# Pool tail: an early one-row gather from `rows_d` before the expert gathers, and a deeper gather lead (`AHEAD` 6 to 8)

A Trainium2 kernel in raw Bass, reviewed for correctness before it was run.

## The reference

~~~python
import numpy as np
import jax
import jax.numpy as jnp
def _softmax(x, axis=-1):
    return jax.nn.softmax(x, axis=axis)
def _gelu(x):
    return jax.nn.gelu(x, approximate=True)
def _silu(x):
    return jax.nn.silu(x)
def _sigmoid(x):
    return jax.nn.sigmoid(x)
def _layernorm(x, axis=-1, eps=1e-05):
    m = jnp.mean(x, axis=axis, keepdims=True)
    v = jnp.var(x, axis=axis, keepdims=True)
    return (x - m) / jnp.sqrt(v + eps)
def _scatter_add(tgt, idx, src, axis=0):
    return tgt.at[idx].add(src)
def _segment_sum(src, seg, n):
    return jax.ops.segment_sum(src, seg, n)
kernel_name = 'mk_seq_preln_d1_jaxref_r8_3629d3'
def setup_inputs(seed: int=0):
    np.random.seed(seed)
    _w = jnp.asarray
    def _L0_attn_setup():
        import jax, jax.numpy as jnp
        import numpy as np
        D_MODEL = 128
        D_STATE = 16
        D_CONV = 4
        EXPAND = 2
        D_INNER = D_MODEL * EXPAND
        def soft_clamp(x, lo, hi, sharp):
            c = (hi + lo) / 2.0
            r = (hi - lo) / 2.0
            return jnp.tanh((x - c) / (r + 1e-08) * sharp) / sharp * r + c
        key = jax.random.key(seed)
        ks = jax.random.split(key, 9)
        B, L = (2, 128)
        x = jax.random.normal(ks[0], (B, L, D_MODEL), jnp.float32)
        norm_w = jnp.ones((D_MODEL,), jnp.float32)
        W_in = jax.random.normal(ks[1], (2 * D_INNER, D_MODEL), jnp.float32) * 0.02
        conv_w = jax.random.normal(ks[2], (D_INNER, 1, D_CONV), jnp.float32) * 0.02
        conv_b = jnp.zeros((D_INNER,), jnp.float32)
        W_dt = jax.random.normal(ks[3], (D_INNER, D_INNER), jnp.float32) * 0.02
        b_dt = jnp.full((D_INNER,), -2.0, jnp.float32)
        W_B = jax.random.normal(ks[4], (D_STATE, D_INNER), jnp.float32) * 0.02
        W_C = jax.random.normal(ks[5], (D_STATE, D_INNER), jnp.float32) * 0.02
        A_log = jax.random.normal(ks[6], (D_INNER, D_STATE), jnp.float32) * 0.1
        D_param = jnp.full((D_INNER,), 0.1, jnp.float32)
        W_out = jax.random.normal(ks[7], (D_MODEL, D_INNER), jnp.float32) * 0.02
        residual_scale = jnp.asarray(0.3, jnp.float32)
        return dict(x=x, norm_w=norm_w, W_in=W_in, conv_w=conv_w, conv_b=conv_b, W_dt=W_dt, b_dt=b_dt, W_B=W_B, W_C=W_C, A_log=A_log, D_param=D_param, W_out=W_out, residual_scale=residual_scale)
    _L0_attn_in = _L0_attn_setup()
    def _L0_ffn_setup():
        import jax, jax.numpy as jnp
        import numpy as np
        key = jax.random.key(seed)
        k1, k2, k3, k4 = jax.random.split(key, 4)
        B, T, M = (4, 256, 128)
        E, F = (16, 512)
        x = jax.random.normal(k1, (B, T, M), dtype=jnp.float32) * 0.02
        Wg = jax.random.normal(k2, (M, E), dtype=jnp.float32) * 0.02
        w1 = jax.random.normal(k3, (E, M, F), dtype=jnp.float32) * 0.02
        w2 = jax.random.normal(k4, (E, F, M), dtype=jnp.float32) * 0.02
        return {'x': x, 'Wg': Wg, 'w1': w1, 'w2': w2}
    _L0_ffn_in = _L0_ffn_setup()
    _d = {'L0_attn_x': _L0_attn_in['x'], 'L0_attn_norm_w': _L0_attn_in['norm_w'], 'L0_attn_W_in': _L0_attn_in['W_in'], 'L0_attn_conv_w': _L0_attn_in['conv_w'], 'L0_attn_conv_b': _L0_attn_in['conv_b'], 'L0_attn_W_dt': _L0_attn_in['W_dt'], 'L0_attn_b_dt': _L0_attn_in['b_dt'], 'L0_attn_W_B': _L0_attn_in['W_B'], 'L0_attn_W_C': _L0_attn_in['W_C'], 'L0_attn_A_log': _L0_attn_in['A_log'], 'L0_attn_D_param': _L0_attn_in['D_param'], 'L0_attn_W_out': _L0_attn_in['W_out'], 'L0_attn_residual_scale': _L0_attn_in['residual_scale'], 'L0_ffn_Wg': _L0_ffn_in['Wg'], 'L0_ffn_w1': _L0_ffn_in['w1'], 'L0_ffn_w2': _L0_ffn_in['w2']}
    _x0 = _d['L0_attn_x']
    _d['L0_attn_x'] = jax.random.normal(jax.random.fold_in(jax.random.key(seed), 1), (8, 512, 128), dtype=_x0.dtype)
    del _x0
    return _d
def reference(L0_attn_x, L0_attn_norm_w, L0_attn_W_in, L0_attn_conv_w, L0_attn_conv_b, L0_attn_W_dt, L0_attn_b_dt, L0_attn_W_B, L0_attn_W_C, L0_attn_A_log, L0_attn_D_param, L0_attn_W_out, L0_attn_residual_scale, L0_ffn_Wg, L0_ffn_w1, L0_ffn_w2):
    def _L0_attn_ref(x, norm_w, W_in, conv_w, conv_b, W_dt, b_dt, W_B, W_C, A_log, D_param, W_out, residual_scale):
        import jax, jax.numpy as jnp
        import numpy as np
        D_MODEL = 128
        D_STATE = 16
        D_CONV = 4
        EXPAND = 2
        D_INNER = D_MODEL * EXPAND
        def soft_clamp(x, lo, hi, sharp):
            c = (hi + lo) / 2.0
            r = (hi - lo) / 2.0
            return jnp.tanh((x - c) / (r + 1e-08) * sharp) / sharp * r + c
        B, L, _ = x.shape
        var = jnp.mean(x * x, axis=-1, keepdims=True)
        xn = x * jax.lax.rsqrt(var + 1e-06) * norm_w
        proj = xn @ W_in.T
        x_branch, gate = (proj[..., :D_INNER], proj[..., D_INNER:])
        xc = jax.lax.conv_general_dilated(jnp.swapaxes(x_branch, 1, 2), conv_w, (1,), [(D_CONV - 1, 0)], dimension_numbers=('NCH', 'OIH', 'NCH'), feature_group_count=D_INNER)
        xc = xc + conv_b[None, :, None]
        xc = jnp.swapaxes(xc, 1, 2)
        xc = xc * jax.nn.sigmoid(xc)
        dt = soft_clamp(jax.nn.softplus(xc @ W_dt.T + b_dt), 0.001, 0.1, 0.5)
        Bp = xc @ W_B.T
        Cp = xc @ W_C.T
        A = -jnp.exp(soft_clamp(A_log, -5.0, 5.0, 0.5))
        dt_A = soft_clamp(dt[..., None] * A[None, None], -8.0, 8.0, 0.5)
        dA = jnp.exp(dt_A)
        dB = dt[..., None] * Bp[:, :, None, :]
        h0 = jnp.zeros((B, D_INNER, D_STATE), jnp.float32)
        def step(h, inp):
            dA_t, dB_t, x_t, C_t, t = inp
            h = h * dA_t + dB_t * x_t[:, :, None]
            nrm = jnp.sqrt(jnp.sum(h * h, axis=(1, 2), keepdims=True))
            fac = jnp.minimum(20.0 / (nrm + 1e-08), 1.0)
            h = jnp.where(t % 10 == 0, h * fac, h)
            y = jnp.einsum('bdn,bn->bd', h, C_t) + D_param * x_t
            return (h, y)
        xs = (jnp.swapaxes(dA, 0, 1), jnp.swapaxes(dB, 0, 1), jnp.swapaxes(xc, 0, 1), jnp.swapaxes(Cp, 0, 1), jnp.arange(L))
        _, ys = jax.lax.scan(step, h0, xs)
        x_ssm = jnp.swapaxes(ys, 0, 1)
        x_out = x_ssm * (gate * jax.nn.sigmoid(gate)) @ W_out.T
        scale = jax.nn.sigmoid(residual_scale) * 0.5
        return x + scale * x_out
    def _L0_ffn_ref(x, Wg, w1, w2):
        import jax, jax.numpy as jnp
        import numpy as np
        d = x.shape[-1]
        xr = x.reshape(-1, d)
        S = xr.shape[0]
        E = Wg.shape[1]
        C = (S + E - 1) // E
        gate = jax.nn.softmax(xr @ Wg, axis=-1)
        idx = jnp.argmax(gate, axis=1)
        gates_s = jnp.take_along_axis(gate, idx[:, None], axis=1)[:, 0]
        onehot = jax.nn.one_hot(idx, E, dtype=jnp.int32)
        loc = jnp.sum((jnp.cumsum(onehot, axis=0) - 1) * onehot, axis=1)
        valid = loc < C
        loc_pad = jnp.minimum(loc, C)
        dispatched = jnp.zeros((E, C + 1, d), dtype=x.dtype).at[idx, loc_pad].set(xr)
        dispatched = dispatched[:, :C]
        h = jax.nn.relu(jnp.einsum('ecm,emf->ecf', dispatched, w1))
        expert_out = jnp.einsum('ecf,efm->ecm', h, w2)
        gathered = expert_out[idx, jnp.minimum(loc, C - 1)]
        combined = gathered * (gates_s * valid.astype(x.dtype))[:, None]
        return combined.reshape(x.shape)
    x = L0_attn_x
    x = x + _L0_attn_ref(_layernorm(x, axis=-1), L0_attn_norm_w, L0_attn_W_in, L0_attn_conv_w, L0_attn_conv_b, L0_attn_W_dt, L0_attn_b_dt, L0_attn_W_B, L0_attn_W_C, L0_attn_A_log, L0_attn_D_param, L0_attn_W_out, L0_attn_residual_scale)
    x = x + _L0_ffn_ref(_layernorm(x, axis=-1), L0_ffn_Wg, L0_ffn_w1, L0_ffn_w2)
    return x
_drawn_inputs = setup_inputs
def setup_inputs(seed=0):
    import zlib
    import numpy as np
    out = dict(_drawn_inputs(seed))
    spreads = {'L0_attn_norm_w': (1.0, 0.6),
     'L0_attn_conv_b': (0.0, 0.8),
     'L0_attn_b_dt': (-2.0, 0.6),
     'L0_attn_D_param': (0.10000000149011612, 0.6)}
    factors = {'L0_attn_W_in': 8.0,
     'L0_attn_conv_w': 8.0,
     'L0_attn_W_dt': 8.0,
     'L0_attn_W_B': 8.0,
     'L0_attn_W_C': 8.0,
     'L0_attn_A_log': 8.0,
     'L0_attn_W_out': 8.0,
     'L0_ffn_Wg': 8.0,
     'L0_ffn_w1': 8.0,
     'L0_ffn_w2': 8.0}
    for name, (base, spread) in spreads.items():
        noise = np.random.default_rng([zlib.crc32(name.encode()), seed]).standard_normal(out[name].shape)
        drawn = base * np.exp(spread * noise) if base else spread * noise
        out[name] = jnp.asarray(drawn.astype(out[name].dtype))
    for name, factor in factors.items():
        out[name] = (out[name] * factor).astype(out[name].dtype)
    return out
~~~

## The kernel before

This version passed the check below.

Parts that the change does not touch are left out, as marked.

~~~python
from contextlib import ExitStack
import concourse.bass as bass
from concourse import mybir
ALU = mybir.AluOpType
ACT = mybir.ActivationFunctionType
AX_X = mybir.AxisListType.X
F32 = mybir.dt.float32
BF16 = mybir.dt.bfloat16
I32 = mybir.dt.int32
P = 128
SEG = 10
SLOT = SEG + 1
SPW = 6
HALF = 3
WIN = SPW * SEG
COLS = WIN + 1
TAPS = 4
GRID = WIN + TAPS
RING = 3
LNK = 6
EPS_LN, EPS_RMS = 1e-5, 1e-6
NO_TOKEN = 65536.0
MAX_NORM = 20.0
# ... lines 24 to 27 left out
def mamba_moe(nc, x, norm_w, W_in, conv_w, conv_b, W_dt, b_dt, W_B, W_C, A_log, D_param, W_out,
              residual_scale, Wg, w1, w2, out):
    B, T, DM = x.shape
    DI, NST = A_log.shape
    E, _, F = w1.shape
    H = DI // P
    RH = NST * B
    ROWS = H * RH
    NSEG = (T + SEG - 1) // SEG
    NWIN = (NSEG + SPW - 1) // SPW
    TILES = B * GRID // P
    TOK = B * T
    NT = TOK // P
    CAP = (TOK + E - 1) // E
    FC = F // P
    CT = CAP // P
    assert DM == P and TILES * P == 512 and CAP == 256 and NWIN == 9 and B * SEG * H == 160
    BS = B * SEG
    GRAN = [(0, 82), (82, 128), (128, 210), (210, ROWS)]
    NG = len(GRAN)
    SQROW = 208
    SQC = H * NST + 1
    CP0 = 8
    CGRP = [(0, 6), (6, CP0)]
    NP = NST - CP0
    WHOLE = [0, 1, 2, 3, 4, 5, 6, 7, 15, 16, 17, 18, 19, 20, 30, 31]
    HALVES = [k for k in range(H * NST) if k not in WHOLE]
    PARTS = 3
    BROW = 2 * 32 + 1
    with ExitStack() as ctx:
        def sb(name, shape, dt=F32):
            return ctx.enter_context(nc.sbuf_tensor(name, shape, dt))
        def sem(name):
            return ctx.enter_context(nc.semaphore(name))
        def dram(name, shape):
            return nc.dram_tensor(name, shape, F32, kind="Internal").ap()
# ... lines 64 to 68 left out
        xx_d = dram("xx_d", (NWIN, P, TILES * DM))
        rows_d = dram("rows_d", (TOK, 2 * DM))
        lg_d = dram("lg_d", (TOK, E))
        outr = out.rearrange("b t d -> (b t) d")
        ident = sb("ident", [P, P])
# ... lines 74 to 99 left out
        tri = sb("tri", [P, P])
        iota_i = sb("iota_i", [P, P], I32)
        z = sb("z", [P, H * NST * B * WIN])
        h = sb("h", [P, RING, ROWS * SLOT])
# ... lines 104 to 136 left out
        ps = ctx.enter_context(nc.psum_tensor("ps", [P, 8, 512], F32))
        CBANK = (3, 4)
        YB, PA, PB = 5, 6, 7
        FCOL = H * BS
        NCOL = FCOL + B
        LCOL = NCOL + SQC
# ... lines 143 to 167 left out
        st_b = sem("st_b"); st_c = sem("st_c"); st_b0 = sem("st_b0"); st_xx = sem("st_xx")
        st_x1 = sem("st_x1"); st_lg = sem("st_lg")
        const_pool = sem("const_pool"); const_dve = sem("const_dve"); asc_s = sem("asc_s")
        taps_a = sem("taps_a"); taps_v = sem("taps_v"); wtr_done = sem("wtr_done"); nwh_s = sem("nwh_s")
# ... lines 172 to 179 left out
        ln_step = sem("ln_step"); dt_step = sem("dt_step")
        cs_ready = sem("cs_ready"); cs_split = sem("cs_split"); bsb_ready = sem("bsb_ready"); b0_ready = sem("b0_ready")
        u_done = sem("u_done")
        tanh_done = sem("tanh_done")
        exp_done = sem("exp_done"); bm_done = sem("bm_done"); gscan = sem("gscan")
        sq_done = sem("sq_done"); nrm_done = sem("nrm_done")
        s8_ready = sem("s8_ready"); fac_done = sem("fac_done")
        rec_done = sem("rec_done")
        h0_ready = sem("h0_ready"); cb_done = sem("cb_done"); cm_done = sem("cm_done"); cp_done = sem("cp_done")
        y_done = sem("y_done"); yg_done = sem("yg_done"); pre_done = sem("pre_done")
        last_root = sem("last_root"); h2_last = sem("h2_last"); op_done = sem("op_done"); x1_done = sem("x1_done"); st2_done = sem("st2_done")
        rstd2_done = sem("rstd2_done"); h2_ready = sem("h2_ready"); h2T_done = sem("h2T_done")
        h2T_ready = sem("h2T_ready"); lg_done = sem("lg_done"); lg_ready = sem("lg_ready")
        stat_step = sem("stat_step"); stat2_step = sem("stat2_step")
        N_SMALL = 5
        LAST_SEGS = NSEG - SPW * (NWIN - 1)
        LS = NSEG - 1
        LAST_STEPS = T - SEG * LS
        assert LAST_STEPS == 2
        last_done = sem("last_done"); cp_last = sem("cp_last")
        def steps(S):
            return LAST_STEPS if S == LS else SEG
        def residual(o):
            return (xx, xnb) if o == NWIN - 1 else (xxr, h2b)
        def turned(o):
            return xnT_h2 if o == NWIN - 1 else h2T
        def logits(o):
            return lg_last if o == NWIN - 1 else lgb
        def lg_place(o):
            if o < NWIN - 2:
                return YB, LCOL
            return (PB, CBANK[0])[o - NWIN + 2], 0
        def place_of(S):
            return S // SPW, S % SPW
        xnT_h2 = xnT[:].rearrange("p b t -> p (b t)").rearrange("p (i m) -> p i m", m=P)
        lg_last = thx[:, 1, 0:TILES * E].rearrange("p (i e) -> p i e", e=E)
        rstd_last = lnp[:, 0, :]
        dAf = scr[:]
        hf_ = h[:].rearrange("p r c -> p (r c)")
        NS = E * CT
        def take(area, start, *shape):
            n = 1
            for d in shape:
                n *= d
            flat = area[:, start:start + n]
            names = "abcd"[:len(shape)]
            pat = " ".join(names)
            sizes = {c: d for c, d in zip(names, shape)}
            return (flat if len(shape) == 1 else flat.rearrange(f"p ({pat}) -> p {pat}", **sizes)), start + n
        WR = 4
        AHEAD = 6
        LOK = 8
        o = 0
        xs, o = take(z, o, E, CT, 2 * DM)
        w1s, o = take(z, o, WR, F)
        w2s, o = take(z, o, WR, FC, DM)
        ohlo, o = take(z, o, NT * P // 2)
        ohlo = ohlo.bitcast(BF16).rearrange("p (q l k) -> p q l k", l=P, k=LOK)
        iofull, o = take(z, o, LOK * P // 2)
        iofull = iofull.bitcast(BF16).rearrange("p (l k) -> p l k", k=LOK)
        iot, o = take(z, o, NT * NS // 2)
        iot = iot.bitcast(BF16).rearrange("p (c k) -> p c k", k=NT)
        hTs, o = take(hf_, 0, 2, FC, CAP)
        xTs, o = take(hf_, o, 2, CAP)
        ohhi, o = take(hf_, o, NT * NS // 2)
        ohhi = ohhi.bitcast(BF16).rearrange("p (c k) -> p c k", k=NT)
        idw, o = take(hf_, o, NT * NS)
        idw = idw.bitcast(BF16).rearrange("p (f c k) -> p f c k", f=2, c=NS)
        gtw, o = take(hf_, o, NT * NS * 3 // 2)
        gtw = gtw.bitcast(BF16).rearrange("p (f c k) -> p f c k", f=3, c=NS)
        o = 0
        lga, o = take(dAf, o, NT * E)
        em, o = take(dAf, o, NT * E)
        ex, o = take(dAf, o, NT * E)
        cand, o = take(dAf, o, NT * E)
        def half(o, n):
            t, o = take(dAf, o, n // 2)
            return t.bitcast(BF16), o
        ohe, o = half(o, NT * E)
        eq, o = half(o, NT * E)
        pick, o = half(o, NT * E)
        iomk, o = half(o, NT * E)
        iome, o = half(o, NT * E)
        cum, o = take(dAf, o, NT * E)
        keep, o = take(dAf, o, NT * E)
        mx, o = take(dAf, o, NT)
        im, o = half(o, NT)
        loc, o = take(dAf, o, NT)
        upper, o = take(dAf, o, NT)
        tile_no, o = half(o, NT)
        lo, o = half(o, NT)
        se, o = take(dAf, o, NT)
        gw, o = take(dAf, o, NT)
        part1, o = take(dAf, o, 1)
        place, o = half(o, NT)
        held, o = take(dAf, o, NS)
        gparts, o = take(dAf, o, 3 * NT // 2)
        gparts = gparts.bitcast(BF16).rearrange("p (f k) -> p f k", f=3)
        iol, o = take(dAf, o, P)
        empty, o = take(dAf, o, NS)
        gs, o = take(dAf, o, NS)
        tot = bst[:].rearrange("p i c -> p (i c)")[:, 0:E]
        totp = bst2[:].rearrange("p i c -> p (i c)")[:, 0:E]
        sidx = sb("sidx", [P, NS], I32)
        gidx = sb("gidx", [P, NS], I32)
        PRE, SLOTS, GATES = 0, 6, 7
        ld_lg = sem("ld_lg")
        ld_w1 = [sem(f"ld_w1{k}") for k in range(WR)]
        ld_w2 = [sem(f"ld_w2{k}") for k in range(WR)]
        iol_ready = sem("iol_ready"); full_ready = sem("full_ready")
        gathered = [sem(f"gathered{k}") for k in range(E)]
        scattered = sem("scattered")
        rt = sem("rt"); em_ready = sem("em_ready"); ex_done = sem("ex_done")
        tot_ready = sem("tot_ready"); pre_mm = sem("pre_mm"); pre_read = sem("pre_read")
        hi_ready = sem("hi_ready"); lo_ready = sem("lo_ready"); places_in = sem("places_in")
        gtw_done = sem("gtw_done"); slots_done = sem("slots_done"); gates_done = sem("gates_done")
        gs_ready = sem("gs_ready"); idx_ready = sem("idx_ready")
        xeT_done = sem("xeT_done"); xeT_ready = sem("xeT_ready"); up_done = sem("up_done")
        relu_a = sem("relu_a"); relu_b = sem("relu_b"); down_done = sem("down_done")
        fin_made = sem("fin_made")
        def sp_tail(sp):
            sp.wait_ge(exp_done, NG * NSEG)
            def load_w1(e, k):
                sp.dma_start(w1s[:, k, :], w1[bass.ds(e, 1)].rearrange("o m f -> (o m) f")).then_inc(ld_w1[k], 16)
            def load_w2(e, k):
                sp.dma_start(w2s[:, k], w2[bass.ds(e, 1)].rearrange("o (c p) m -> (o p) c m", p=P)).then_inc(ld_w2[k], 16)
            for e in range(WR):
                load_w1(e, e)
                load_w2(e, e)
            for e in range(E - WR):
                sp.wait_ge(up_done, 2 * (e + 1))
                load_w1(e + WR, e % WR)
                sp.wait_ge(down_done, e + 1)
                load_w2(e + WR, e % WR)
            sp.wait_ge(scattered, 16 * NS)
        def pool_tail(pool):
            def gather(e):
                for t in range(CT):
                    i = CT * e + t
                    pool.indirect_dma_start(xs[:, e, t, :], None, rows_d,
                                            bass.IndirectOffsetOnAxis(ap=gidx[:, i:i + 1], axis=0),
                                            bounds_check=TOK - 1, oob_is_err=False).then_inc(gathered[e], 16)
            def scatter(e):
                for t in range(CT):
                    i = CT * e + t
                    pool.indirect_dma_start(outr, bass.IndirectOffsetOnAxis(ap=sidx[:, i:i + 1], axis=0),
                                            xs[:, e, t, DM:2 * DM], None,
                                            bounds_check=TOK - 1, oob_is_err=False).then_inc(scattered, 16)
            pool.wait_ge(st_x1, 96 * NWIN)
            pool.wait_ge(idx_ready, 1)
            for e in range(AHEAD):
                gather(e)
            pool.wait_ge(idx_ready, 2)
            for e in range(E):
                pool.wait_ge(fin_made, e + 1)
                scatter(e)
                if e + AHEAD < E:
                    gather(e + AHEAD)
        def act_tail(act):
            act.wait_ge(iol_ready, 1)
            act.copy(iofull, iol.unsqueeze(2).to_broadcast([P, P, LOK])).then_inc(full_ready, 1)
            act.wait_ge(em_ready, 1)
            act.activation(ex, em, ACT.Exp).then_inc(ex_done, 1)
            act.wait_ge(hi_ready, 1)
            act.activation(idw[:, 0], ohhi, ACT.Identity, scale=part1).then_inc(hi_ready, 1)
            def turn_in(e, q):
                act.wait_ge(xeT_done, e + 1)
                at_least(act, up_done, 2 * (e - 1))
                act.copy(xTs[:, q, :], ps[:, q, 0:CAP]).then_inc(xeT_ready, 1)
            def relu(e, q):
                act.wait_ge(up_done, 2 * e + 1)
                at_least(act, down_done, e - 1)
                act.activation(hTs[:, q, 0:2].rearrange("p c s -> p (c s)"), ps[:, 2 + 2 * q, :],
                               ACT.Relu).then_inc(relu_a, 1)
            turn_in(0, 0)
            for e in range(1, E):
                turn_in(e, e % 2)
                relu(e - 1, (e - 1) % 2)
            relu(E - 1, (E - 1) % 2)
        def route_step(dve, n):
            def step(ins):
                n[0] += 1
                ins.then_inc(rt, 1)
                dve.wait_ge(rt, n[0])
            return step
        def route_consts(dve, n):
            step = route_step(dve, n)
            dve.tensor_copy(part1, sidx[:, 0:1])
            dve.memset(keep, 1.0)
            dve.tensor_copy(iol, iota_i[:]).then_inc(iol_ready, 1)
            dve.wait_ge(iol_ready, 1)
            step(dve.memset(keep.rearrange("p (e k) -> p e k", k=NT)[:, :, 0], 0.0))
            dve.tensor_scalar(iomk.rearrange("p (k e) -> p k e", e=E), iol[:, 0:E].unsqueeze(1).to_broadcast([P, NT, E]),
                              float(-E), None, ALU.add)
            dve.tensor_scalar(iome.rearrange("p (e k) -> p e k", k=NT), iol[:, 0:E].unsqueeze(2).to_broadcast([P, E, NT]),
                              float(-E), None, ALU.add)
            dve.tensor_copy(place, iol[:, 0:NT])
            step(dve.tensor_scalar(iot, iol[:, 0:NS].unsqueeze(2).to_broadcast([P, NS, NT]), float(-NS), None, ALU.add))
        def dve_tail(dve, n):
            v3 = lambda t: t.rearrange("p (k e) -> p k e", e=E)
# ... lines 380 to 390 left out
            dve.wait_ge(pre_mm, 1)
            dve.tensor_scalar(totp, ps[:, PRE, 0:E], -1.0, None, ALU.add).then_inc(pre_read, 1)
            dve.wait_ge(pre_read, 1)
            step(dve.tensor_tensor(e3(cand), e3(cum), totp.unsqueeze(2).to_broadcast([P, E, NT]), ALU.add))
            step(dve.tensor_tensor(v3(cum).rearrange("p k e -> p e k"), e3(cand), e3(ohe), ALU.mult))
            step(dve.tensor_reduce(loc, v3(cum), AX_X, ALU.add))
            step(dve.tensor_scalar(upper, loc, float(P), None, ALU.is_ge))
            dve.scalar_tensor_tensor(out=tile_no, in0=im, scalar=float(CT), in1=upper, op0=ALU.mult, op1=ALU.add)
            step(dve.scalar_tensor_tensor(out=lo, in0=upper, scalar=float(-P), in1=loc, op0=ALU.mult, op1=ALU.add))
            dve.tensor_tensor(ohhi, iot, tile_no.unsqueeze(1).to_broadcast([P, NS, NT]), ALU.is_equal).then_inc(hi_ready, 1)
# ... lines 401 to 421 left out
            def relu(e, q):
                dve.wait_ge(up_done, 2 * e + 2)
                at_least(dve, down_done, e - 1)
                dve.tensor_scalar(hTs[:, q, 2:4].rearrange("p c s -> p (c s)"), ps[:, 3 + 2 * q, :], 0.0, None,
                                  ALU.max).then_inc(relu_b, 1)
            def take_out(e):
                dve.wait_ge(down_done, e + 1)
                dve.wait_ge(gathered[e], 16 * CT)
                for t in range(CT):
                    kept = xs[:, e, t, DM:2 * DM]
                    ins = dve.scalar_tensor_tensor(out=kept, in0=ps[:, 6 + e % 2, t * P:(t + 1) * P],
                                                   scalar=gs[:, CT * e + t:CT * e + t + 1], in1=kept,
                                                   op0=ALU.mult, op1=ALU.add)
                ins.then_inc(fin_made, 1)
# ... lines 436 to 446 left out
        def pe_tail(pe):
# ... lines 448 to 463 left out
            def turn(e, k):
                pe.wait_ge(gathered[e], 16 * CT)
                at_least(pe, xeT_ready, e - 1)
                for t in range(CT):
                    ins = pe.transpose(ps[:, k, t * P:(t + 1) * P], xs[:, e, t, 0:DM], ident[:])
                ins.then_inc(xeT_done, 1)
            def up(e, k):
# ... lines 471 to 482 left out
            def down(e, k):
# ... lines 484 to 487 left out
                at_least(pe, fin_made, e - 1)
                for t in range(CT):
                    for c in range(FC):
                        ins = pe.matmul(ps[:, 6 + q, t * P:(t + 1) * P], hTs[:, q, c, t * P:(t + 1) * P],
# ... lines 492 to 513 left out
        def _(sp):
# ... lines 515 to 576 left out
            def load_xx(o):
                at_least(sp, st_x1, 96 * o)
                sp.wait_ge(st_xx, 16 * (o + 1))
                sp.dma_start(xxr[:].rearrange("p i m -> p (i m)"), xx_d[o]).then_inc(ld_xx, 16)
            def store_out(o, n):
# ... lines 582 to 585 left out
                res, nrm2 = residual(o)
                for buf, dst, width, c0 in ((nrm2, rows_d, 2 * DM, 0), (res, rows_d, 2 * DM, DM), (res, outr, DM, 0)):
                    for q in range(2):
                        d = dst[bass.ds(WIN * o + q * T, (TILES - 1) * 2 * T + n), c0:c0 + DM]
                        d = bass.AP(tensor=d.tensor, offset=d.offset,
                                    ap=[[width, n], [2 * T * width, TILES], [1, DM]])
                        sp.dma_start(d, buf[q * GRID + 3:q * GRID + 3 + n, :, :]).then_inc(st_x1, 16)
            def store_lg(o, n):
                sp.wait_ge(lg_ready, o + 1)
                for q in range(2):
                    d = lg_d[bass.ds(WIN * o + q * T, (TILES - 1) * 2 * T + n), :]
                    d = bass.AP(tensor=d.tensor, offset=d.offset,
                                ap=[[E, n], [2 * T * E, TILES], [1, E]])
                    sp.dma_start(d, logits(o)[q * GRID + 3:q * GRID + 3 + n, :, :]).then_inc(st_lg, 16)
            store_xx(0)
# ... lines 601 to 614 left out
            load_cd(0)
            for S in range(NSEG):
                w, s = place_of(S)
                if s == 3 and w + 1 < NWIN:
                    load_cq(w + 1)
                if S + 2 < NSEG:
                    spread_b(S + 2)
                if S + 1 < NSEG:
                    spread_cp(S + 1)
                    load_cd(S + 1)
# ... lines 625 to 644 left out
            sp_tail(sp)
            sp.wait_ge(st_x1, 96 * NWIN)
        @block.gpsimd
        def _(pool):
            pool.memset(ident[:], 0.0).then_inc(const_pool, 1)
            pool.wait_ge(const_pool, 1)
            pool.affine_select(out=ident[:], in_=ident[:], compare_op=ALU.not_equal, fill=1.0, base=0,
                               pattern=[[-1, P]], channel_multiplier=1).then_inc(const_pool, 1)
            a1, nmean = lnp[:, 4, :], lnp[:, 5, :]
            def ln_pool(v, part):
# ... lines 655 to 704 left out
                        us.unsqueeze(1).to_broadcast([P, NST, B, SEG]),
                        bb[:, S % RING, :].rearrange("p (n b t) -> p n b t", b=B, t=SEG),
                        ALU.mult).then_inc(bm_done, 1)
            def c_last(S):
                pool.wait_ge(ld_cc[S % RING], 16 * (S // RING + 1))
                pool.wait_ge(gscan, NG * (S + 1))
                if S == LS:
                    pool.wait_ge(last_done, 1)
                n = steps(S)
                m = rows(h, S % RING).rearrange("p (f r) t -> p f r t", f=H)[:, :, CP0 * B:NST * B, 0:n]
                pool.tensor_tensor(m, m, cc4[:, S % RING, :].rearrange("p (r t) -> p r t", t=SEG)[:, :, 0:n]
                                   .unsqueeze(1).to_broadcast([P, H, NP * B, n]),
                                   ALU.mult).then_inc(cp_last if S == LS else cp_done, 1)
            def split_c(v):
                pool.wait_ge(ld_cq, 16 * (v + 1))
                for part in range(1, PARTS):
                    src = cq[:, part - 1]
                    pool.tensor_tensor(cq[:, part], src, upper_half(src), ALU.subtract).then_inc(cs_split, 1)
                    pool.wait_ge(cs_split, 2 * v + part)
            def root(k):
                pool.wait_ge(s8_ready, k + 1)
                pool.tensor_tensor(fac8[:], s8[:], neghalf_e[0:B, 0:1], ALU.pow).then_inc(rec_done, 1)
            def out_pool(o):
                pool.wait_ge(st2_done, o + 1)
                pool.tensor_tensor(ve2[:], mv2[:, :, 1], eps_ln, ALU.add).then_inc(rstd2_done, 1)
                pool.tensor_tensor(nmean2[:], mv2[:, :, 0], minus4[:], ALU.mult).then_inc(rstd2_done, 1)
                pool.wait_ge(rstd2_done, 4 * o + 1)
                pool.tensor_tensor(rstd2[:], ve2[:], neghalf_e[:], ALU.pow).then_inc(rstd2_done, 1)
                pool.wait_ge(rstd2_done, 4 * o + 3)
                pool.tensor_tensor(nbias2[:], nmean2[:], rstd2[:], ALU.mult).then_inc(rstd2_done, 1)
            def root_last():
                pool.wait_ge(st2_done, NWIN)
                pool.wait_ge(xx_made, NWIN)
                pool.tensor_tensor(ve2[:], mv[:, :, 1], eps_ln, ALU.add).then_inc(last_root, 1)
                pool.wait_ge(last_root, 1)
                pool.tensor_tensor(rstd_last, ve2[:], neghalf_e[:], ALU.pow).then_inc(last_root, 1)
            pool.wait_ge(const_dve, 1)
            pool.wait_ge(const_pool, 2)
            pool.wait_ge(ld_cb, 16 * PARTS)
            for n, row in enumerate((1, 2, 2)):
                v = cbr[32 * row:32 * row + 1, :]
                pool.tensor_tensor(v, v, upper_half(v), ALU.subtract).then_inc(cb_split, 1)
                pool.wait_ge(cb_split, n + 2)
            ln_pool_first()
            pool.memset(tri[:], 1.0).then_inc(const_pool, 1)
            pool.wait_ge(const_pool, 3)
            pool.affine_select(out=tri[:], in_=tri[:], compare_op=ALU.is_gt, fill=0.0, base=0,
                               pattern=[[1, P]], channel_multiplier=-1).then_inc(const_pool, 1)
            pool.iota(iota_i[:], [[1, P]], base=0, channel_multiplier=0).then_inc(const_pool, 1)
            pool.iota(sidx[:], [[0, NT]], base=NT, channel_multiplier=NT).then_inc(const_pool, 1)
            for part in range(4):
                ln_pool(1, part)
            pool.wait_ge(pre_done, 1 + H)
            make_u(0, 0)
            root(0)
            products(0, [0])
            make_u(0, 1)
            products(0, [1])
            split_c(0)
            for S in range(NSEG):
                w, s = place_of(S)
                v1, v2, o = w + 1, w + 2, w - 1
                if S > 0:
                    c_last(S - 1)
                if s == 5 and v1 < NWIN:
                    make_u(v1, 1)
                if v2 < NWIN:
                    if s == (0 if w > 0 else 1):
                        ln_pool(v2, 0)
                        ln_pool(v2, 1)
                    if s == (1 if w > 0 else 2):
                        ln_pool(v2, 2)
                    if s == 2:
                        ln_pool(v2, 3)
                if s == 4 and v1 < NWIN:
                    make_u(v1, 0)
                if S + 1 < NSEG:
                    products(S + 1, [0])
                    if s == 3 and v1 < NWIN:
                        split_c(v1)
                    if s == 3 and 0 <= o < NWIN - 2:
                        out_pool(o)
                    products(S + 1, [1])
                    root(S + 1)
            c_last(NSEG - 1)
            out_pool(NWIN - 2)
            root_last()
            pool_tail(pool)
        @block.scalar
        def _(act):
            act.dma_start(win_n, W_in.rearrange("(k p) c -> p k c", p=P)).then_inc(ld_tap, 16)
            act.dma_start(conv_c[:], conv_w.rearrange("(k p) o t -> p k (o t)", p=P)).then_inc(ld_tap, 16)
            act.dma_start(nw[:], norm_w.rearrange("(p o) -> p o", o=1)).then_inc(ld_small, 16)
            act.wait_ge(cb_split, 1)
            for part in range(PARTS):
                act.dma_start(cbr[32 * part:32 * part + 1, :], conv_b.unsqueeze(0)).then_inc(ld_cb, 16)
            act.wait_ge(ld_tap, 32)
            for k in range(TAPS):
                ins = act.activation(nat[:, k, :], win_n[:, 0, :], ACT.Identity, scale=conv_c[:, 0, k:k + 1])
            ins.then_inc(taps_a, 1)
            act.wait_ge(ld_small, 16 * N_SMALL)
# ... lines 806 to 817 left out
            def decay(G):
                S, g = G // NG, G % NG
                w, s = place_of(S)
                r0, r1 = GRAN[g]
# ... lines 822 to 825 left out
                act.activation(region(G)[:, 0:(r1 - r0) * SLOT].rearrange("p (r c) -> p r c", c=SLOT)[:, :, 1:1 + n],
                               zall[:, r0:r1, SEG * s:SEG * s + n], ACT.Exp, scale=16.0).then_inc(exp_done, 1)
            def square_last(S, part):
                act.wait_ge(gscan, NG * S + 3 + part)
                if part == 0:
                    act.wait_ge(nrm_done, S + 1)
# ... lines 832 to 884 left out
            def make_h2(o):
                act.wait_ge(rstd2_done, 4 * (o + 1))
                res, nrm2 = residual(o)
                at_least(act, st_x1, 96 * o)
                at_least(act, h2T_done, o)
                for i in range(TILES):
# ... lines 891 to 901 left out
            def row_tanh(v, k, t0, t1):
# ... lines 903 to 907 left out
                if v > 0:
                    S_last = SPW * (v - 1) + (HALF if t1 <= HALF * SEG else SPW) - 1
                    act.wait_ge(exp_done, NG * S_last + part_of(k) + 1)
                hf, n = k // NST, k % NST
                act.activation(zrow[:, k, :, t0:t1],
# ... lines 913 to 956 left out
            decay(1)
            for S in range(NSEG):
                w, s = place_of(S)
                v1, v2, o = w + 1, w + 2, w - 1
                prep, ln, out_ = v1 < NWIN, v2 < NWIN, o >= 0
                if S == 0:
                    opening_rows(16, 27, WIN)
                decay(NG * S + 2)
                if S == 0:
                    opening_rows(27, 32, WIN)
                elif s == 3:
                    first_half(v1, 0, 3)
                decay(NG * S + 3)
                if s == 0 and w > 0:
                    if prep:
# ... lines 972 to 987 left out
                elif s == 5:
                    whole(v1, 5, 7)
                if S + 1 < NSEG:
                    square_last(S, 0)
                if S == 0:
# ... lines 993 to 1001 left out
                elif s == 5:
                    whole(v1, 7, 8)
                if S + 1 < NSEG:
                    square_last(S, 1)
                if S == 0:
# ... lines 1007 to 1011 left out
                if s == (3 if w == NWIN - 1 else 4) and out_:
                    evac_h2T(o)
                if S + 1 < NSEG:
                    decay(NG * S + 4)
                    decay(NG * S + 5)
                if s == 0:
                    second_half(w, 0 if w == 0 else 3, 14)
# ... lines 1019 to 1039 left out
        def _(dve):
# ... lines 1041 to 1057 left out
            dve.wait_ge(const_dve, 4)
            dve.memset(bass.AP(tensor=sel[:].tensor, offset=sel[:].offset, ap=[sel[:].ap[0], [B + 1, B]]),
                       1.0 / MAX_NORM ** 2).then_inc(const_dve, 1)
            def ln_stats(v, src, b6, m2, ready, count, step, done):
# ... lines 1062 to 1138 left out
            def scan(S, g):
                G = NG * S + g
                dve.wait_ge(exp_done, G + 1)
                dve.wait_ge(bm_done, H * S + (1, 1, 2, 2)[g])
                if g == 0:
# ... lines 1144 to 1147 left out
            def last_step():
# ... lines 1149 to 1151 left out
                for g in range(NG):
                    G = NG * LS + g
                    r0, r1 = GRAN[g]
                    dve.wait_ge(exp_done, G + 1)
                    dve.tensor_tensor(sqb[:, r0:r1], hr[:, r0:r1, 0],
                                      region(G)[:, 0:(r1 - r0) * SLOT].rearrange("p (r c) -> p r c", c=SLOT)[:, :, 1],
                                      ALU.mult).then_inc(gscan, 1)
                dve.wait_ge(gscan, NG * NSEG)
                dve.wait_ge(bm_done, H * NSEG)
                dve.tensor_tensor(hr[:, :, 1], hr[:, :, 1], sqb[:, 0:ROWS], ALU.add).then_inc(last_done, 1)
            def last_y():
# ... lines 1163 to 1167 left out
                sl = sgn[:, w % 2].rearrange("p f (b c) -> p f b c", c=COLS)[:, :, :, SEG * s:SEG * s + n]
                dve.wait_ge(cm_done, 4 * NSEG)
                dve.wait_ge(cp_last, 1)
                dve.wait_ge(sg_made, 2 * NWIN)
# ... lines 1172 to 1183 left out
            def c_mult(S, j, n0, n1):
# ... lines 1185 to 1187 left out
                else:
                    dve.wait_ge(gscan, NG * (S + 1))
                bk, c0, n = CBANK[j], (n0 - CGRP[j][0]) * BS, steps(S)
                m = rows(h, S % RING).rearrange("p (f r) t -> p f r t", f=H)[:, :, n0 * B:n1 * B, 0:n]
# ... lines 1192 to 1222 left out
            for k in range(TAPS):
                ins = dve.tensor_scalar(nat[:, TAPS + k, :], win_n[:, 1, :], conv_c[:, 1, k:k + 1], None, ALU.mult)
            ins.then_inc(taps_v, 1)
            dve.wait_ge(ld_small, 16 * N_SMALL)
            dve.tensor_scalar(nwh[:], nw[:], 0.5 * (1.0 + EPS_RMS) ** -0.5, None, ALU.mult).then_inc(nwh_s, 1)
            norm_x(0)
            dve.wait_ge(nwh_s, 1)
            dve.wait_ge(wtr_done, 1)
            dve.tensor_scalar(wT[:, 0:4, :].rearrange("p k c -> p (k c)"), bank(0), nwh[:, 0:1], None,
                              ALU.mult).then_inc(w_x0, 1)
            add_norm(0)
# ... lines 1234 to 1237 left out
            for hf in range(H):
                dve.tensor_scalar(diag_d[:, hf, :], ident[:], dpar[:, hf:hf + 1], None, ALU.mult).then_inc(rs_s, 1)
            dve.wait_ge(w_x1, 1)
            dve.wait_ge(w_rest, 1)
# ... lines 1242 to 1271 left out
            restart(0, h_first)
            for S in range(NSEG):
                w, s = place_of(S)
                v1, v2, o = w + 1, w + 2, w - 1
                prep, out_ = v1 < NWIN, o >= 0
                last = S + 1 == NSEG
                if last:
                    last_step()
# ... lines 1280 to 1328 left out
        def _(pe):
# ... lines 1330 to 1372 left out
            def project_x(v, hf, k0=0, k1=TAPS):
# ... lines 1374 to 1381 left out
                if k0 == 0:
                    if v == 0:
                        pe.wait_ge(cb_split, 4)
                    pe.matmul(bankc((PA, PB)[hf]), upper_half(cbr[:, hf * P:(hf + 1) * P]), half_b[:],
                              start=True, stop=False)
                for k in range(k0, k1):
                    ins = pe.matmul(bankc((PA, PB)[hf]), wT[:, hf * TAPS + k, :], xnT[:, :, k:k + COLS],
                                    start=False, stop=(k == TAPS - 1))
                if k1 == TAPS:
                    ins.then_inc(xh_done, 1)
# ... lines 1392 to 1416 left out
            def project_out(o, i0=0, i1=TILES):
                bk = PA
                if o == NWIN - 1:
                    pe.wait_ge(yg_done, NSEG)
                    bk = CBANK[0]
                elif i0 == 0:
# ... lines 1423 to 1485 left out
            def sum_states(S, n0, n1):
                hr = rows(h, S % RING).rearrange("p (f r) t -> p f r t", f=H)
                for n in range(n0, n1):
                    pe.matmul(ps[:, YB, 0:H * BS], ident[:], hr[:, :, n * B:(n + 1) * B, 0:SEG],
                              start=(n == 0), stop=False)
            def sum_y(S):
                w, s = place_of(S)
# ... lines 1493 to 1498 left out
                for hf in range(H):
                    ins = pe.matmul(ps[:, YB, hf * BS:(hf + 1) * BS], diag_d[:, hf, :],
                                    xc[:, w % 3, hf, :].rearrange("p (b c) -> p b c", c=COLS)[:, :, SEG * s:SEG * (s + 1)],
                                    start=False, stop=(hf == H - 1))
                ins.then_inc(y_done, 1)
            turn_weights()
# ... lines 1505 to 1532 left out
            pe.wait_ge(rs_s, 4)
            for S in range(NSEG):
                w, s = place_of(S)
                v1, v2, o = w + 1, w + 2, w - 1
                prep, ln, out_ = v1 < NWIN, v2 < NWIN, o >= 0
                last = S + 1 == NSEG
                if last:
                    spread_c(S, 0)
# ... lines 1541 to 1569 left out
                if S == 2:
                    for _ in range(2):
                        keep_clock(CBANK[1])
                idling = SPW * (NWIN - 2) + HALF <= S < NSEG - 2
                if idling:
                    if w == NWIN - 2 and s == HALF:
# ... lines 1576 to 1591 left out
                if s == 5 and ln:
                    project_x(v2, 1, 2, 3)
                if S + 2 == NSEG:
                    project_out(o, 2, TILES)
                norm_spread(S + 1)
# ... lines 1597 to 1612 left out
                if s == 5 and ln:
                    project_x(v2, 1, 3, 4)
            route(NWIN - 1, NSEG)
            pe_tail(pe)
_INS = ['L0_attn_x', 'L0_attn_norm_w', 'L0_attn_W_in', 'L0_attn_conv_w', 'L0_attn_conv_b', 'L0_attn_W_dt',
        'L0_attn_b_dt', 'L0_attn_W_B', 'L0_attn_W_C', 'L0_attn_A_log', 'L0_attn_D_param', 'L0_attn_W_out',
        'L0_attn_residual_scale', 'L0_ffn_Wg', 'L0_ffn_w1', 'L0_ffn_w2']
def kernel(**inputs):
# ... lines 1621 to 1623 left out
    from concourse.bass_utils import run_bass_kernel_spmd as _run
    nc = _bacc.Bacc("TRN2", target_bir_lowering=False, num_devices=1)
    arrays, args = {}, []
    for name in _INS:
# ... lines 1628 to 1631 left out
        args.append(nc.dram_tensor(f"in_{name}_dram", a.shape, _mybir.dt.from_np(a.dtype), kind="ExternalInput").ap())
    shape = inputs['L0_attn_x'].shape
    args.append(nc.dram_tensor("out_0_dram", shape, _mybir.dt.float32, kind="ExternalOutput").ap())
# ... lines 1635 to 1638 left out
~~~

## The change

The first indirect gather on the Pool queue carries a start-up cost that sat on the path between routing and the first expert. The change issues one throwaway gather of row 0 into the last slot of `xs` while the last window is still being finished and routed, so that the real gathers start warm. It waits until `z` is free, the zero index is ready and earlier windows' rows are stored, and it drains before real gathers begin. `AHEAD` rises to 8 so that more expert inputs are in flight before the first expert finishes.

~~~diff
--- before.py
+++ after.py
@@ -226,9 +226,9 @@
             pat = " ".join(names)
             sizes = {c: d for c, d in zip(names, shape)}
             return (flat if len(shape) == 1 else flat.rearrange(f"p ({pat}) -> p {pat}", **sizes)), start + n
         WR = 4
-        AHEAD = 6
+        AHEAD = 8
         LOK = 8
         o = 0
         xs, o = take(z, o, E, CT, 2 * DM)
         w1s, o = take(z, o, WR, F)
@@ -281,15 +281,16 @@
         tot = bst[:].rearrange("p i c -> p (i c)")[:, 0:E]
         totp = bst2[:].rearrange("p i c -> p (i c)")[:, 0:E]
         sidx = sb("sidx", [P, NS], I32)
         gidx = sb("gidx", [P, NS], I32)
+        row0 = sb("row0", [P, 1], I32)
         PRE, SLOTS, GATES = 0, 6, 7
         ld_lg = sem("ld_lg")
         ld_w1 = [sem(f"ld_w1{k}") for k in range(WR)]
         ld_w2 = [sem(f"ld_w2{k}") for k in range(WR)]
         iol_ready = sem("iol_ready"); full_ready = sem("full_ready")
         gathered = [sem(f"gathered{k}") for k in range(E)]
-        scattered = sem("scattered")
+        scattered = sem("scattered"); row0_ready = sem("row0_ready"); first_gather = sem("first_gather")
         rt = sem("rt"); em_ready = sem("em_ready"); ex_done = sem("ex_done")
         tot_ready = sem("tot_ready"); pre_mm = sem("pre_mm"); pre_read = sem("pre_read")
         hi_ready = sem("hi_ready"); lo_ready = sem("lo_ready"); places_in = sem("places_in")
         gtw_done = sem("gtw_done"); slots_done = sem("slots_done"); gates_done = sem("gates_done")
@@ -324,8 +325,15 @@
                     i = CT * e + t
                     pool.indirect_dma_start(outr, bass.IndirectOffsetOnAxis(ap=sidx[:, i:i + 1], axis=0),
                                             xs[:, e, t, DM:2 * DM], None,
                                             bounds_check=TOK - 1, oob_is_err=False).then_inc(scattered, 16)
+            pool.wait_ge(exp_done, NG * NSEG)
+            pool.wait_ge(row0_ready, 1)
+            pool.wait_ge(st_x1, 96 * (NWIN - 1))
+            pool.indirect_dma_start(xs[:, E - 1, CT - 1, :], None, rows_d,
+                                    bass.IndirectOffsetOnAxis(ap=row0[:, 0:1], axis=0),
+                                    bounds_check=TOK - 1, oob_is_err=False).then_inc(first_gather, 16)
+            pool.wait_ge(first_gather, 16)
             pool.wait_ge(st_x1, 96 * NWIN)
             pool.wait_ge(idx_ready, 1)
             for e in range(AHEAD):
                 gather(e)
@@ -751,8 +759,9 @@
             pool.affine_select(out=tri[:], in_=tri[:], compare_op=ALU.is_gt, fill=0.0, base=0,
                                pattern=[[1, P]], channel_multiplier=-1).then_inc(const_pool, 1)
             pool.iota(iota_i[:], [[1, P]], base=0, channel_multiplier=0).then_inc(const_pool, 1)
             pool.iota(sidx[:], [[0, NT]], base=NT, channel_multiplier=NT).then_inc(const_pool, 1)
+            pool.iota(row0[:], [[0, 1]], base=0, channel_multiplier=0).then_inc(row0_ready, 1)
             for part in range(4):
                 ln_pool(1, part)
             pool.wait_ge(pre_done, 1 + H)
             make_u(0, 0)
~~~

## The check

The check is the build for the chip, then a run in the instruction-level simulator with its race detector on. The run must end, and the outputs must be finite and agree with the reference within bounds. The ways it can end:

A. it passes
B. a data race: two accesses to the same memory (SBUF, PSUM or DRAM) that nothing orders, a PSUM bank conflict among them
C. a semaphore race: a wait that different increments can meet, or an increment or clear that is not ordered with a wait and can change what the wait sees
D. deadlock or hang: instructions wait on each other for ever, whether the build finds the cycle, the simulator stops, or the run times out
E. NaN or inf turns up in an output or on the way
F. wrong values: finite, but they differ from the reference by more than the check allows
G. a read of memory that was never written or still holds another tile's data, or an access out of bounds
H. the build refuses the kernel: no space, an operand or instruction that the hardware rules do not allow, or a check of the builder such as low-precision accumulation
I. the chip stops the program with an error

## The review, before the run

**Destination.** `xs[:, E-1, CT-1, :]` is floats 7936 to 8191 of `z`, which are tanh rows k = 16 and 17. The last reader of `z` is ACT's Exp. `pool.wait_ge(exp_done, NG * NSEG)` waits for all 4·52 = 208 of them. `sp_tail` relies on the same wait before it writes `w1s` at float 8192, the rest of row 17. The carve-up ends at exactly 15360 floats, so `xs` shares nothing with `w1s`, `ohlo` or `iot`. `first_gather` is waited to 16 before any real gather, so the later write of the slot by `gather(15)` is ordered. Safe.

**Index.** `row0` is `[P, 1]` int32. The iota pattern `[[0, 1]]` with multiplier 0 writes zeros. It has its own semaphore, so the counts of `const_pool` do not move. Repeating a source row is legal in a gather. Safe.

**AHEAD = 8.** The first loop issues experts 0 to 7 and the second issues 8 to 15, each once. Every expert has its own `xs` slot and its own `gathered[e]`, waited at 32. No slot is reused and no new wait cycle appears. Sixteen gathers of 128 rows are a modest descriptor load.

**Deadlock.** Pool reaches the tail after `out_pool(NWIN - 2)` and `root_last()`. The stores that it now waits for need nothing later from Pool. SP reaches `sp_tail` after its stores.

**Source contents.** Row 0 is token 0, and `store_out(0)` writes both of its halves. `make_h2(o)` waits `at_least(act, st_x1, 96 * o)`, so windows 0 to 6 have landed before window 7 is stored. The bytes read are initialised. If the detector counted an indirect read as all of `rows_d`, the stores of window 8 would conflict with it. Many unordered indirect scatters into `outr` already pass, so exact addresses are more likely.

**The new wait on `st_x1`.** This place deserves the least trust: `pool.wait_ge(st_x1, 96 * (NWIN - 1))`, which is 768. Each `store_out` issues six DMAs of 16, or 96 increments. For 768 to mean "windows 0 to 7", no DMA of `store_out(8)` may be in flight before the last increment of `store_out(7)`.

For the earlier windows, `make_h2(o)` and `load_xx(o)` give that order, because they wait for 96·o before the shared buffers `xxr` and `h2b` are refilled. The last window does not use those buffers: `residual(NWIN - 1)` returns `(xx, xnb)`.

It does not pass through `make_h2` either. That function waits `rstd2_done` at 4·(o + 1), which is 36 for o = 8. `out_pool` runs for o = 0 to 7 only and gives 32. The last window goes through `root_last`, `last_root` and `h2_last`, and no visible line there waits for `st_x1` at 768.

`out_pool(7)` is directly followed by `root_last()`, and no visible line orders the increments of the two sets of stores. For a semaphore check the count may be, for example, 672 + 80 + 16, with one DMA of window 7 left out and one of window 8 counted. The Trainium skill, "DMA: Bandwidth & Descriptors", says that two DMAs in flight on one semaphore can fill each other's count, and that DMAs on one queue do not complete in order.

The old Pool wait was for the total, 96·NWIN, which is unambiguous. The values 96 to 672 are guarded by the reuse waits. 768 is new and appears unguarded. Row 0 would still hold right data, but a semaphore check should object. Per-slot `ld_w1`, `ld_w2` and `gathered` show that the code elsewhere avoids such a shared count. A wait at 96 would have served. The four omitted lines at the head of `store_out` could close this.

**Space.** One 4-byte column and two semaphores are added, which is unlikely to overflow. Output numerics do not change.

A 0.35, B 0.10, C 0.47, D 0.02, E 0.01, F 0.01, G 0.01, H 0.02, I 0.01

Forecast: C

## The result

The version failed with a semaphore race.

~~~text
SemaphoreRace: SP (I-774) increments semaphore 126:st_x1 from 768 to 784 and is not ordered after Pool (I-1944)'s wait for it >= 768, which can be met by SP (I-759) (incremented it to 688), SP (I-760) (incremented it to 704), SP (I-761) (incremented it to 720), SP (I-762) (incremented it to 736), SP (I-763) (incremented it to 752), SP (I-764) (incremented it to 768) and also by SP (I-760) (incremented it to 704), SP (I-761) (incremented it to 720), SP (I-762) (incremented it to 736), SP (I-763) (incremented it to 752), SP (I-764) (incremented it to 768) and this update: on hardware the wait may pass after either.
~~~

## The repair

A later version passed the same check. Against the failing version:

~~~diff
--- before.py
+++ after.py
@@ -322,22 +322,22 @@
                                             bounds_check=TOK - 1, oob_is_err=False).then_inc(gathered[e], 16)
             def scatter(e):
                 for t in range(CT):
                     i = CT * e + t
                     pool.indirect_dma_start(outr, bass.IndirectOffsetOnAxis(ap=sidx[:, i:i + 1], axis=0),
                                             xs[:, e, t, DM:2 * DM], None,
                                             bounds_check=TOK - 1, oob_is_err=False).then_inc(scattered, 16)
             pool.wait_ge(exp_done, NG * NSEG)
             pool.wait_ge(row0_ready, 1)
-            pool.wait_ge(st_x1, 96 * (NWIN - 1))
-            pool.indirect_dma_start(xs[:, E - 1, CT - 1, :], None, rows_d,
+            pool.wait_ge(h2_ready, NWIN - 1)
+            pool.indirect_dma_start(xs[:, E - 1, CT - 1, :], None, rows_d[0:WIN * (NWIN - 2)],
                                     bass.IndirectOffsetOnAxis(ap=row0[:, 0:1], axis=0),
-                                    bounds_check=TOK - 1, oob_is_err=False).then_inc(first_gather, 16)
+                                    bounds_check=WIN * (NWIN - 2) - 1, oob_is_err=False).then_inc(first_gather, 16)
             pool.wait_ge(first_gather, 16)
             pool.wait_ge(st_x1, 96 * NWIN)
             pool.wait_ge(idx_ready, 1)
             for e in range(AHEAD):
                 gather(e)
             pool.wait_ge(idx_ready, 2)
             for e in range(E):
                 pool.wait_ge(fin_made, e + 1)
                 scatter(e)
~~~

## Why

**The fault.** The line is `pool.wait_ge(st_x1, 96 * (NWIN - 1))`. With `NWIN` = 9 it waits for 768, and it is meant to say that the stores of windows 0 to 7 have landed.

`store_out` issues six DMAs, three entries of its tuple times two values of `q`, each with `.then_inc(st_x1, 16)`. A window therefore adds 96. Windows 0 to 6 bring the count to 672, and the six DMAs of window 7 carry it from 688 to 768. These are I-759 to I-764 in the message. The next increment, I-774 from 768 to 784, is the first of window 8.

The message gives two sets that meet 768. One is I-759 to I-764. The other leaves out I-759 and puts in I-774: 672 + 5·16 + 16 = 768. In the second case Pool passes without window 7's first store being counted.

**Why nothing excludes the second set.** For earlier windows, `make_h2(o)` has `at_least(act, st_x1, 96 * o)`, so a window's rows are not made before the previous stores have landed. Window 8 uses other buffers: `residual(o)` returns `(xx, xnb)` for it. No store of window 7 has to empty them first, and no visible line there waits for `st_x1` at 768.

Nor is I-774 ordered after Pool's wait. In Pool's code `root_last()`, which raises `last_root`, comes before `pool_tail(pool)`. No visible line makes SP's window-8 stores wait for anything Pool does after the new wait.

**The repair.** The curing line is `pool.wait_ge(h2_ready, NWIN - 1)`. It takes Pool off the unfinished count of `st_x1`. The lines that raise `h2_ready` are left out. If `make_h2` raises it once per window on ACT, as its name and count suggest, the value 8 means that `make_h2(7)` ran. That call had already waited for `st_x1` at 672. So the stores of windows 0 to 6 have landed, by a wait that no later store can help to meet.

That is a weaker promise than windows 0 to 7, and the source is cut to match. `rows_d[0:WIN * (NWIN - 2)]` is rows 0 to 419. With 512 rows per sequence, these are times 0 to 419 of the first sequence, exactly windows 0 to 6 there. Window 7 starts at row 420 and window 8 at row 480, so neither writes into the slice. `bounds_check=WIN * (NWIN - 2) - 1` follows the slice.

On that reading this cures the ambiguity rather than hiding it, because the ordering now rests on stores that have landed. `row0`, `row0_ready`, `first_gather`, the `exp_done` wait and `AHEAD = 8` stay as they were and have nothing to do with the fault. The later `pool.wait_ge(st_x1, 96 * NWIN)` also stays. It waits for all 54 increments, so only one set meets it.

**Not settled.** The result does not show whether the narrowed source was needed for the check. The gather reads only row 0, but the failing form named the whole of `rows_d` while window 8's stores could be in flight, and the run stopped at the semaphore. Whether a wait change alone would pass is not run. Nothing shown says whether the early gather saves time.

## On a chip

The Trainium skill page "DMA: Bandwidth & Descriptors" says that with two DMAs in flight on one semaphore, the later one's increments can satisfy a wait meant for the earlier. By the code, this kernel would probably still give right results, since the gather reads only row 0, which landed with window 0, and `gather(15)` writes into the same slot only after `first_gather` is waited for. No chip run is shown.

## The review in hindsight

The review forecast C, and its mechanism is the tool's. The deciding step was the question whether any DMA of `store_out(8)` can be in flight before the last increment of `store_out(7)`. It was answered by setting the reuse wait in `make_h2` against `residual(NWIN - 1)`, which gives the last window its own buffers. Its example "672 + 80 + 16" is the tool's second set.

One flaw is real: "A wait at 96 would have served" is stated as fact. By the same reuse argument it is plausible, but it is not run, and the repair that passed took another semaphore and also narrowed the source. The doubt about an indirect read counted as all of `rows_d` was left open; the result does not settle it either.

## What to carry to other kernels

When a new wait is put on a semaphore that several DMAs raise, ask whether a later DMA can be in flight before all those the wait is meant to cover have landed; if so, the count does not say which have landed. A wait for the total of every increment the semaphore gets can be met by one set alone, and a partial count of DMA increments is sound only where something holds back the next batch until the previous one has landed. Check the last trip separately: here it used its own buffers and so lost the reuse wait that kept the earlier counts unambiguous.
